# Hand-synchronised fp32 recommender kernel: clamped bag gather and mean, fuse layer, and a two-pass hi/lo float32r projection

A Trainium2 kernel in raw Bass, reviewed for correctness before it was run.

## The reference

~~~python
import numpy as np
import jax
import jax.numpy as jnp
def _softmax(x, axis=-1):
    return jax.nn.softmax(x, axis=axis)
def _gelu(x):
    return jax.nn.gelu(x, approximate=True)
def _silu(x):
    return jax.nn.silu(x)
def _sigmoid(x):
    return jax.nn.sigmoid(x)
def _layernorm(x, axis=-1, eps=1e-05):
    m = jnp.mean(x, axis=axis, keepdims=True)
    v = jnp.var(x, axis=axis, keepdims=True)
    return (x - m) / jnp.sqrt(v + eps)
def _scatter_add(tgt, idx, src, axis=0):
    return tgt.at[idx].add(src)
def _segment_sum(src, seg, n):
    return jax.ops.segment_sum(src, seg, n)
kernel_name = 'mk_rec_standalone_d1_rec_r8_3043a9'
def setup_inputs(seed: int=0):
    np.random.seed(seed)
    _w = jnp.asarray
    def _rec_inputs():
        import jax
        import jax.numpy as jnp
        _rk = jax.random.key(seed)
        r_user_rep = -0.000928989 + 1.00043 * jax.random.normal(jax.random.fold_in(_rk, 1), (1024, 512), jnp.float32)
        r_indices = jnp.stack([jax.random.randint(jax.random.fold_in(jax.random.fold_in(_rk, 2), 0), (1024,), 55, 99965, jnp.int32), jax.random.randint(jax.random.fold_in(jax.random.fold_in(_rk, 2), 1), (1024,), 48, 12496, jnp.int32), jax.random.randint(jax.random.fold_in(jax.random.fold_in(_rk, 2), 2), (1024,), 45, 99915, jnp.int32), jax.random.randint(jax.random.fold_in(jax.random.fold_in(_rk, 2), 3), (1024,), 60, 99946, jnp.int32), jax.random.randint(jax.random.fold_in(jax.random.fold_in(_rk, 2), 4), (1024,), 7, 99948, jnp.int32), jax.random.randint(jax.random.fold_in(jax.random.fold_in(_rk, 2), 5), (1024,), 33, 99999, jnp.int32), jax.random.randint(jax.random.fold_in(jax.random.fold_in(_rk, 2), 6), (1024,), 75, 99987, jnp.int32), jax.random.randint(jax.random.fold_in(jax.random.fold_in(_rk, 2), 7), (1024,), 20, 99950, jnp.int32), jax.random.randint(jax.random.fold_in(jax.random.fold_in(_rk, 2), 8), (1024,), 14, 99970, jnp.int32), jax.random.randint(jax.random.fold_in(jax.random.fold_in(_rk, 2), 9), (1024,), 36, 99989, jnp.int32), jax.random.randint(jax.random.fold_in(jax.random.fold_in(_rk, 2), 10), (1024,), 4, 99993, jnp.int32), jax.random.randint(jax.random.fold_in(jax.random.fold_in(_rk, 2), 11), (1024,), 56, 99973, jnp.int32), jax.random.randint(jax.random.fold_in(jax.random.fold_in(_rk, 2), 12), (1024,), 15, 99974, jnp.int32), jax.random.randint(jax.random.fold_in(jax.random.fold_in(_rk, 2), 13), (1024,), 97, 99986, jnp.int32), jax.random.randint(jax.random.fold_in(jax.random.fold_in(_rk, 2), 14), (1024,), 23, 99998, jnp.int32), jax.random.randint(jax.random.fold_in(jax.random.fold_in(_rk, 2), 15), (1024,), 57, 99994, jnp.int32), jax.random.randint(jax.random.fold_in(jax.random.fold_in(_rk, 2), 16), (1024,), 6, 12495, jnp.int32), jax.random.randint(jax.random.fold_in(jax.random.fold_in(_rk, 2), 17), (1024,), 1, 12469, jnp.int32), jax.random.randint(jax.random.fold_in(jax.random.fold_in(_rk, 2), 18), (1024,), 24, 99879, jnp.int32), jax.random.randint(jax.random.fold_in(jax.random.fold_in(_rk, 2), 19), (1024,), 200, 99973, jnp.int32), jax.random.randint(jax.random.fold_in(jax.random.fold_in(_rk, 2), 20), (1024,), 89, 12495, jnp.int32), jax.random.randint(jax.random.fold_in(jax.random.fold_in(_rk, 2), 21), (1024,), 68, 99881, jnp.int32), jax.random.randint(jax.random.fold_in(jax.random.fold_in(_rk, 2), 22), (1024,), 2, 99901, jnp.int32), jax.random.randint(jax.random.fold_in(jax.random.fold_in(_rk, 2), 23), (1024,), 74, 12479, jnp.int32), jax.random.randint(jax.random.fold_in(jax.random.fold_in(_rk, 2), 24), (1024,), 53, 99950, jnp.int32), jax.random.randint(jax.random.fold_in(jax.random.fold_in(_rk, 2), 25), (1024,), 69, 99982, jnp.int32), jax.random.randint(jax.random.fold_in(jax.random.fold_in(_rk, 2), 26), (1024,), 175, 99910, jnp.int32), jax.random.randint(jax.random.fold_in(jax.random.fold_in(_rk, 2), 27), (1024,), 135, 99953, jnp.int32), jax.random.randint(jax.random.fold_in(jax.random.fold_in(_rk, 2), 28), (1024,), 19, 99994, jnp.int32), jax.random.randint(jax.random.fold_in(jax.random.fold_in(_rk, 2), 29), (1024,), 122, 99955, jnp.int32), jax.random.randint(jax.random.fold_in(jax.random.fold_in(_rk, 2), 30), (1024,), 8, 99927, jnp.int32), jax.random.randint(jax.random.fold_in(jax.random.fold_in(_rk, 2), 31), (1024,), 13, 99979, jnp.int32), jax.random.randint(jax.random.fold_in(jax.random.fold_in(_rk, 2), 32), (1024,), 120, 99930, jnp.int32), jax.random.randint(jax.random.fold_in(jax.random.fold_in(_rk, 2), 33), (1024,), 5, 99972, jnp.int32), jax.random.randint(jax.random.fold_in(jax.random.fold_in(_rk, 2), 34), (1024,), 81, 99879, jnp.int32), jax.random.randint(jax.random.fold_in(jax.random.fold_in(_rk, 2), 35), (1024,), 2, 99958, jnp.int32), jax.random.randint(jax.random.fold_in(jax.random.fold_in(_rk, 2), 36), (1024,), 2, 99998, jnp.int32), jax.random.randint(jax.random.fold_in(jax.random.fold_in(_rk, 2), 37), (1024,), 57, 99983, jnp.int32), jax.random.randint(jax.random.fold_in(jax.random.fold_in(_rk, 2), 38), (1024,), 63, 99987, jnp.int32), jax.random.randint(jax.random.fold_in(jax.random.fold_in(_rk, 2), 39), (1024,), 35, 99956, jnp.int32), jax.random.randint(jax.random.fold_in(jax.random.fold_in(_rk, 2), 40), (1024,), 1, 12490, jnp.int32), jax.random.randint(jax.random.fold_in(jax.random.fold_in(_rk, 2), 41), (1024,), 27, 99969, jnp.int32), jax.random.randint(jax.random.fold_in(jax.random.fold_in(_rk, 2), 42), (1024,), 0, 12495, jnp.int32), jax.random.randint(jax.random.fold_in(jax.random.fold_in(_rk, 2), 43), (1024,), 25, 99926, jnp.int32), jax.random.randint(jax.random.fold_in(jax.random.fold_in(_rk, 2), 44), (1024,), 28, 99839, jnp.int32), jax.random.randint(jax.random.fold_in(jax.random.fold_in(_rk, 2), 45), (1024,), 5, 99986, jnp.int32), jax.random.randint(jax.random.fold_in(jax.random.fold_in(_rk, 2), 46), (1024,), 20, 99986, jnp.int32), jax.random.randint(jax.random.fold_in(jax.random.fold_in(_rk, 2), 47), (1024,), 4, 99981, jnp.int32), jax.random.randint(jax.random.fold_in(jax.random.fold_in(_rk, 2), 48), (1024,), 55, 99954, jnp.int32), jax.random.randint(jax.random.fold_in(jax.random.fold_in(_rk, 2), 49), (1024,), 21, 99978, jnp.int32)], axis=1)
        return (r_user_rep, r_indices)
    r_user_rep, r_indices = _rec_inputs()
    def _L0_rec_setup():
        import jax, jax.numpy as jnp
        import numpy as np
        key = jax.random.key(seed)
        ks = jax.random.split(key, 6)
        B, K, V, H = (256, 50, 12500, 512)
        return {'user_rep': jax.random.normal(ks[0], (B, H), dtype=jnp.float32), 'indices': jax.random.randint(ks[1], (B, K), 0, V, dtype=jnp.int64), 'item_embeddings': jax.random.normal(ks[2], (V, H), dtype=jnp.float32), 'W_fuse': jax.random.normal(ks[3], (2 * H, H), dtype=jnp.float32) * (1.0 / np.sqrt(2 * H)), 'b_fuse': jnp.zeros((H,), dtype=jnp.float32), 'W_proj': jax.random.normal(ks[4], (H, V), dtype=jnp.float32) * (1.0 / np.sqrt(H)), 'b_proj': jnp.zeros((V,), dtype=jnp.float32)}
    _L0_rec_all = _L0_rec_setup()
    _L0_rec_in = {k: v for k, v in _L0_rec_all.items() if k in ('item_embeddings', 'W_fuse', 'b_fuse', 'W_proj', 'b_proj')}
    del _L0_rec_all
    return {'r_user_rep': r_user_rep, 'r_indices': r_indices, 'L0_rec_item_embeddings': _L0_rec_in['item_embeddings'], 'L0_rec_W_fuse': _L0_rec_in['W_fuse'], 'L0_rec_b_fuse': _L0_rec_in['b_fuse'], 'L0_rec_W_proj': _L0_rec_in['W_proj'], 'L0_rec_b_proj': _L0_rec_in['b_proj']}
def reference(r_user_rep, r_indices, L0_rec_item_embeddings, L0_rec_W_fuse, L0_rec_b_fuse, L0_rec_W_proj, L0_rec_b_proj):
    import jax
    import jax.numpy as jnp
    def _L0_rec_ref(user_rep, indices, item_embeddings, W_fuse, b_fuse, W_proj, b_proj):
        import jax, jax.numpy as jnp
        import numpy as np
        retrieved = jnp.mean(item_embeddings[indices], axis=1)
        fused_input = jnp.concatenate([user_rep, retrieved], axis=1)
        fused_rep = fused_input @ W_fuse + b_fuse
        logits = fused_rep @ W_proj + b_proj
        return logits
    y = _L0_rec_ref(r_user_rep, r_indices, L0_rec_item_embeddings, L0_rec_W_fuse, L0_rec_b_fuse, L0_rec_W_proj, L0_rec_b_proj)
    return y
_drawn_inputs = setup_inputs
def setup_inputs(seed=0):
    import zlib
    import numpy as np
    out = dict(_drawn_inputs(seed))
    spreads = {'L0_rec_b_fuse': (0.0, 0.1), 'L0_rec_b_proj': (0.0, 0.1)}
    factors = {}
    for name, (base, spread) in spreads.items():
        noise = np.random.default_rng([zlib.crc32(name.encode()), seed]).standard_normal(out[name].shape)
        drawn = base * np.exp(spread * noise) if base else spread * noise
        out[name] = jnp.asarray(drawn.astype(out[name].dtype))
    for name, factor in factors.items():
        out[name] = (out[name] * factor).astype(out[name].dtype)
    return out
~~~

## The kernel

A first version; none has passed the check yet.

The kernel clamps each user's 50 item indices and counts the hits on the last row. It sorts the rest so that 24 masked indirect gathers per block of 128 users cover the bag, with a slow path for overflow. The bag sum is transposed and scaled, pushed through the fuse weights and added to a precomputed user part. The projection splits both operands into float32r high and low parts and accumulates three products per K tile. It walks 25 column chunks twice, for 3 and then 5 user blocks, while the bags of blocks 3 to 7 are summed during the first pass.

~~~python
import concourse.bass as bass
from concourse import mybir
from contextlib import ExitStack
P = 128
USERS, BAG, H, V = 1024, 50, 512, 12500
BLOCKS = USERS // P
KT = H // P
CHUNK = 500
CHUNKS = V // CHUNK
SLOTS = 5
ROUNDS = CHUNKS // SLOTS
GROUP = (3, 5)
BANKS = 5
FAST = 24
RING = 8
LAST = V - 1
ACCS = 2
SUM_STEPS = 2 + FAST + 1
AHEAD = 2
REPLACED = -1.0e9
def program(nc, user_t, indices, items, w_fuse, b_fuse, w_proj, b_proj, out):
    f32, f32r, i32 = mybir.dt.float32, mybir.dt.float32r, mybir.dt.int32
    ALU, ACT, AX = mybir.AluOpType, mybir.ActivationFunctionType, mybir.AxisListType
    w_view = w_proj.rearrange("(t p) n -> p t n", p=P)
    ctx = ExitStack()
    with ctx:
        def sb(name, shape, dt=f32):
            return ctx.enter_context(nc.sbuf_tensor(name, shape, dt))
        def sem(name):
            return ctx.enter_context(nc.semaphore(name))
        chunk_bytes, fused_bytes = KT * CHUNK * 4, KT * USERS * 4
        arena = sb("arena", [P, (SLOTS * chunk_bytes + fused_bytes) // 4])
        at = nc.lookup_mloc(arena).addr
        w_raw = nc.alloc_sbuf_tensor_at("w_raw", [P, SLOTS, KT, CHUNK], f32, offset=at)
        w_lo = nc.alloc_sbuf_tensor_at("w_lo", [P, SLOTS, KT, CHUNK], f32r, offset=at)
        user_part = nc.alloc_sbuf_tensor_at("user_part", [P, KT, USERS], f32, offset=at + SLOTS * chunk_bytes)
        fused_lo = nc.alloc_sbuf_tensor_at("fused_lo", [P, KT, USERS], f32r, offset=at + SLOTS * chunk_bytes)
        w_hi = sb("w_hi", [P, SLOTS, KT, CHUNK], f32r)
        fused_hi = sb("fused_hi", [P, KT, USERS], f32r)
        bias = sb("bias", [P, SLOTS, CHUNK])
        stage = sb("stage", [P, BANKS, CHUNK])
        rows = sb("rows", [P, RING, H])
        spill_row = sb("spill_row", [P, H])
        acc = sb("acc", [P, ACCS, H])
        bag = sb("bag", [P, H])
        mean_t = sb("mean_t", [P, H])
        fused = sb("fused", [P, KT, P])
        wf = sb("wf", [P, 2 * KT, H])
        bf = sb("bf", [P, KT])
        ut = sb("ut", [P, KT, USERS])
        last_row = sb("last_row", [P, H])
        raw_index = sb("raw_index", [P, BLOCKS, BAG], i32)
        wrap = sb("wrap", [P, BLOCKS, BAG])
        key = sb("key", [P, BLOCKS, BAG])
        top = sb("top", [P, BLOCKS, FAST])
        index = sb("index", [P, BLOCKS, FAST], i32)
        mask = sb("mask", [P, BLOCKS, FAST])
        rest_index = sb("rest_index", [P, BLOCKS, BAG], i32)
        rest_mask = sb("rest_mask", [P, BLOCKS, BAG])
        n_last = sb("n_last", [P, BLOCKS])
        now_index = sb("now_index", [P, 2, FAST], i32)
        now_mask = sb("now_mask", [P, FAST])
        spill_index = sb("spill_index", [P, 1], i32)
        spill_mask = sb("spill_mask", [P, 1])
        rest_max = sb("rest_max", [P, 1])
        rest_any = sb("rest_any", [P, 1])
        ones = sb("ones", [P, 1])
        spills = sb("spills", [1, 1], i32)
        ident = sb("ident", [P, P])
        bank = [ctx.enter_context(nc.psum_tensor(f"bank{n}", [P, 512], f32)) for n in range(8)]
        ps_mean, ps_fused, ps_flag = bank[BANKS], bank[BANKS + 1], bank[BANKS + 2]
        index_in, last_in, weights_in = sem("index_in"), sem("last_in"), sem("weights_in")
        w_in = [sem(f"w_in{s}") for s in range(SLOTS)]
        w_hi_done, w_lo_done = sem("w_hi_done"), sem("w_lo_done")
        row_in = [sem(f"row_in{r}") for r in range(RING)]
        vec_step = sem("vec_step")
        zeroed, ident_done, ones_done = sem("zeroed"), sem("ident_done"), sem("ones_done")
        index_now = sem("index_now")
        rest_flagged, flag_summed, flag_ready = sem("rest_flagged"), sem("flag_summed"), sem("flag_ready")
        asked, store_asked = sem("asked"), sem("store_asked")
        spill_closed = sem("spill_closed")
        spill_named, spill_in, spill_added = sem("spill_named"), sem("spill_in"), sem("spill_added")
        user_done, user_kept = sem("user_done"), sem("user_kept")
        bag_turned, mean_ready = sem("bag_turned"), sem("mean_ready")
        fuse_done, fused_ready, fused_hi_done, fused_lo_done = (
            sem("fuse_done"), sem("fused_ready"), sem("fused_hi_done"), sem("fused_lo_done"))
        unit_done = sem("unit_done")
        evacuated = [sem(f"evacuated{k}") for k in range(BANKS)]
        stored = [sem(f"stored{k}") for k in range(BANKS)]
        def flat(t):
            return t[:, :, :].rearrange("p b k -> p (b k)")
        def units(j, g):
            first = sum(GROUP[:g])
            for m in range(GROUP[g]):
                u = j * GROUP[g] + m
                yield first + m, u
        def uses(i, u, g):
            return (SLOTS * GROUP[0] * ROUNDS // BANKS if g else 0) + i * (SLOTS * GROUP[g] // BANKS) + u // BANKS
        def unit_number(i, u, g):
            return (SLOTS * GROUP[0] * ROUNDS if g else 0) + i * (SLOTS * GROUP[g]) + u
        block = ctx.enter_context(nc.Block())
        @block.sync
        def _(sp):
            sp.dma_start(raw_index[:, :, :], indices.rearrange("(b p) k -> p b k", p=P)).then_inc(index_in, 16)
            sp.dma_start(last_row[:, :], items[LAST:V, :].to_broadcast([P, H])).then_inc(last_in, 16)
            sp.dma_start(wf[:, :, :], w_fuse.rearrange("(t p) n -> p t n", p=P)).then_inc(weights_in, 16)
            sp.dma_start(ut[:, :, :], user_t.rearrange("(t p) n -> p t n", p=P)).then_inc(weights_in, 16)
            with nc.allow_non_contiguous_dma(reason="512 biases, once"):
                sp.dma_start(bf[:, :], b_fuse.rearrange("(t p) -> p t", p=P)).then_inc(weights_in, 16)
            def load(slot, chunk_start):
                sp.dma_start(w_raw[:, slot, :, :], w_view[:, :, bass.ds(chunk_start, CHUNK)]).then_inc(w_in[slot], 16)
                sp.dma_start(bias[:, slot, :],
                             b_proj[:, bass.ds(chunk_start, CHUNK)].to_broadcast([P, CHUNK])).then_inc(w_in[slot], 16)
            def store(i, j, g):
                for b, u in units(j, g):
                    k = u % BANKS
                    sp.wait_ge(evacuated[k], uses(i, u, g) + 1)
                    sp.sem_inc(store_asked, 1)
                    sp.dma_start(out[b * P:(b + 1) * P, bass.ds(i * (SLOTS * CHUNK) + j * CHUNK, CHUNK)],
                                 stage[:, k, :]).then_inc(stored[k], 16)
            def body(i, g, then):
                for j in range(SLOTS):
                    slot = (j + SLOTS - 1) % SLOTS
                    if j == 0:
                        load(slot, i * (SLOTS * CHUNK) + slot * CHUNK)
                    elif then is not None:
                        load(slot, then * (SLOTS * CHUNK) + slot * CHUNK)
                    store(i, j, g)
            for slot in range(SLOTS - 1):
                load(slot, slot * CHUNK)
            with sp.Fori(0, ROUNDS - 1) as i:
                body(i, 0, i + 1)
            body(ROUNDS - 1, 0, 0)
            with sp.Fori(0, ROUNDS - 1) as i:
                body(i, 1, i + 1)
            body(ROUNDS - 1, 1, None)
            for k in range(BANKS):
                sp.wait_ge(stored[k], 16 * (BLOCKS * CHUNKS // BANKS))
        @block.gpsimd
        def _(pool):
            pool.memset(ident[:, :], 0.0).then_inc(zeroed, 1)
            pool.memset(ones[:, :], 1.0).then_inc(ones_done, 1)
            pool.wait_ge(zeroed, 1)
            pool.affine_select(out=ident[:, :], in_=ident[:, :], compare_op=ALU.not_equal, fill=1.0,
                               base=0, pattern=[[-1, P]], channel_multiplier=1).then_inc(ident_done, 1)
            bound = pool.to_reg(LAST - 1)
            def fetch(into, entry, done):
                pool.sem_inc(asked, 1)
                pool.indirect_dma_start(into, None, items, bass.IndirectOffsetOnAxis(entry, 0),
                                        bounds_check=bound, oob_is_err=False).then_inc(done, 16)
            def fetch_block(b, half):
                pool.tensor_copy(now_index[:, half, :], flat(index)[:, bass.ds(b * FAST, FAST)]).then_inc(index_now, 1)
                pool.wait_ge(index_now, b + 1)
                for j in range(FAST):
                    if j < RING:
                        pool.wait_ge(vec_step, SORT_STEPS + b * SUM_STEPS - RING + j)
                    else:
                        pool.wait_ge(vec_step, SORT_STEPS + b * SUM_STEPS + 2 + j - RING + 1)
                    fetch(rows[:, j % RING, :], now_index[:, half, j:j + 1], row_in[j % RING])
                pool.wait_ge(flag_ready, 1)
                spill = pool.value_load(spills[0:1, 0:1], min_val=0, max_val=1)
                with pool.If(spill):
                    with pool.Fori(0, BAG) as c:
                        pool.wait_ge(spill_named, b * BAG + c + 1)
                        fetch(spill_row[:, :], spill_index[:, 0:1], spill_in)
            pool.wait_ge(vec_step, SORT_STEPS)
            with pool.Fori(0, BLOCKS // 2) as i:
                fetch_block(2 * i, 0)
                fetch_block(2 * i + 1, 1)
        @block.scalar
        def _(act):
            def split_hi(slot, use):
                act.wait_ge(w_in[slot], 32 * (use + 1))
                nc.scalar.activation(w_hi[:, slot, :, :], w_raw[:, slot, :, :], ACT.Copy).then_inc(w_hi_done, 1)
            def fuse(b):
                act.wait_ge(bag_turned, b + 1)
                nc.scalar.activation(mean_t[:, :], ps_mean[:, :], ACT.Copy, scale=1.0 / BAG).then_inc(mean_ready, 1)
                act.wait_ge(fused_ready, b + 1)
                nc.scalar.activation(fused_hi[:, :, bass.ds(b * P, P)], fused[:, :, :], ACT.Copy).then_inc(fused_hi_done, 1)
            act.wait_ge(weights_in, 48)
            for t in range(KT):
                for half in range(2):
                    n = 2 * t + half
                    act.wait_ge(user_done, n + 1)
                    nc.scalar.activation(user_part[:, t, half * 512:half * 512 + 512], bank[n][:, :], ACT.Identity,
                                         bias=bf[:, t:t + 1]).then_inc(user_kept, 1)
            for slot in range(AHEAD):
                split_hi(slot, 0)
            with act.Fori(0, GROUP[0]) as b:
                fuse(b)
            def body(i, g, ahead=SLOTS):
                for j in range(ahead):
                    slot = (j + AHEAD) % SLOTS
                    split_hi(slot, i + g * ROUNDS + (j + AHEAD) // SLOTS)
                if g == 0:
                    fuse(i + GROUP[0])
            with act.Fori(0, ROUNDS) as i:
                body(i, 0)
            with act.Fori(0, ROUNDS - 1) as i:
                body(i, 1)
            body(ROUNDS - 1, 1, SLOTS - AHEAD)
        @block.tensor
        def _(pe):
            pe.wait_ge(weights_in, 48)
            for t in range(KT):
                for half in range(2):
                    n = 2 * t + half
                    for k in range(KT):
                        mm = nc.tensor.matmul(bank[n][:, :], wf[:, k, t * P:(t + 1) * P],
                                              ut[:, k, half * 512:half * 512 + 512], start=k == 0, stop=k == KT - 1)
                    mm.then_inc(user_done, 1)
            pe.wait_ge(user_kept, 2 * KT)
            pe.wait_ge(rest_flagged, 1)
            pe.wait_ge(ones_done, 1)
            nc.tensor.matmul(ps_flag[0:1, 0:1], rest_any[:, :], ones[:, :], start=True, stop=True).then_inc(flag_summed, 1)
            pe.wait_ge(ident_done, 1)
            def turn_bag(b):
                pe.wait_ge(vec_step, SORT_STEPS + (b + 1) * SUM_STEPS)
                pe.wait_ge(mean_ready, b)
                for t in range(KT):
                    mm = nc.tensor.transpose(ps_mean[:, t * P:(t + 1) * P], bag[:, t * P:(t + 1) * P], ident[:, :])
                mm.then_inc(bag_turned, 1)
            def fuse(b):
                pe.wait_ge(mean_ready, b + 1)
                pe.wait_ge(fused_ready, b)
                for t in range(KT):
                    for k in range(KT):
                        mm = nc.tensor.matmul(ps_fused[:, t * P:(t + 1) * P], wf[:, KT + k, t * P:(t + 1) * P],
                                              mean_t[:, k * P:(k + 1) * P], start=k == 0, stop=k == KT - 1)
                mm.then_inc(fuse_done, 1)
            with pe.Fori(0, GROUP[0]) as b:
                turn_bag(b)
                fuse(b)
            def unit(i, j, b, u, g):
                k = u % BANKS
                pe.wait_ge(evacuated[k], uses(i, u, g))
                for t in range(KT):
                    hi, lo = fused_hi[:, t, b * P:(b + 1) * P], fused_lo[:, t, b * P:(b + 1) * P]
                    nc.tensor.matmul(bank[k][:, 0:CHUNK], hi, w_hi[:, j, t, :], start=t == 0, stop=False)
                    nc.tensor.matmul(bank[k][:, 0:CHUNK], hi, w_lo[:, j, t, :], start=False, stop=False)
                    mm = nc.tensor.matmul(bank[k][:, 0:CHUNK], lo, w_hi[:, j, t, :], start=False, stop=t == KT - 1)
                return mm
            def body(i, g):
                for j in range(SLOTS):
                    pe.wait_ge(w_lo_done, (i + g * ROUNDS) * SLOTS + j + 1)
                    last_chunk = g == 0 and j == SLOTS - 1
                    if last_chunk:
                        turn_bag(i + GROUP[0])
                    for b, u in units(j, g):
                        unit(i, j, b, u, g).then_inc(unit_done, 1)
                        if last_chunk and b == 0:
                            fuse(i + GROUP[0])
            pe.wait_ge(fused_lo_done, GROUP[0])
            with pe.Fori(0, ROUNDS) as i:
                body(i, 0)
            pe.wait_ge(fused_lo_done, BLOCKS)
            with pe.Fori(0, ROUNDS) as i:
                body(i, 1)
        @block.vector
        def _(dve):
            steps = [0]
            def step(instruction):
                steps[0] += 1
                instruction.then_inc(vec_step, 1)
                return steps[0]
            v = nc.vector
            step(v.memset(rows[:, :, :], 0.0))
            step(v.memset(spill_row[:, :], 0.0))
            dve.wait_ge(index_in, 16)
            n = step(v.tensor_scalar(wrap[:, :, :], raw_index[:, :, :], 0.0, float(V), ALU.is_lt, ALU.mult))
            dve.wait_ge(vec_step, n)
            n = step(v.tensor_tensor(key[:, :, :], raw_index[:, :, :], wrap[:, :, :], ALU.add))
            dve.wait_ge(vec_step, n)
            n = step(v.tensor_scalar(key[:, :, :], key[:, :, :], 0.0, float(LAST), ALU.max, ALU.min))
            dve.wait_ge(vec_step, n)
            n = step(v.tensor_scalar(key[:, :, :], key[:, :, :], -1.0, None, ALU.mult))
            dve.wait_ge(vec_step, n)
            n = step(v.tensor_scalar(wrap[:, :, :], key[:, :, :], -float(LAST), None, ALU.is_equal))
            dve.wait_ge(vec_step, n)
            step(v.tensor_reduce(n_last[:, :], wrap[:, :, :], AX.X, ALU.add))
            for e in range(0, FAST, 8):
                for b in range(BLOCKS):
                    n = step(v.max(top[:, b, e:e + 8], key[:, b, :]))
                dve.wait_ge(vec_step, n)
                for b in range(BLOCKS):
                    n = step(v.match_replace(key[:, b, :], top[:, b, e:e + 8], key[:, b, :], REPLACED))
                dve.wait_ge(vec_step, n)
            step(v.tensor_scalar(index[:, :, :], top[:, :, :], -1.0, None, ALU.mult))
            step(v.tensor_scalar(mask[:, :, :], top[:, :, :], -float(LAST), None, ALU.is_gt))
            step(v.tensor_scalar(rest_index[:, :, :], key[:, :, :], -1.0, None, ALU.mult))
            n = step(v.tensor_scalar(rest_mask[:, :, :], key[:, :, :], -float(LAST), None, ALU.is_gt))
            dve.wait_ge(vec_step, n)
            assert steps[0] == SORT_STEPS
            v.tensor_reduce(rest_any[:, :], rest_mask[:, :, :], AX.XY, ALU.max).then_inc(rest_flagged, 1)
            dve.wait_ge(flag_summed, 1)
            v.tensor_scalar(spills[0:1, 0:1], ps_flag[0:1, 0:1], 1.0, None, ALU.min).then_inc(flag_ready, 1)
            dve.wait_ge(flag_ready, 1)
            spill = dve.value_load(spills[0:1, 0:1], min_val=0, max_val=1)
            def sum_start(b):
                done = SORT_STEPS + b * SUM_STEPS
                dve.wait_ge(vec_step, done)
                v.tensor_copy(now_mask[:, :], flat(mask)[:, bass.ds(b * FAST, FAST)]).then_inc(vec_step, 1)
                v.tensor_scalar(acc[:, 0, :], last_row[:, :], n_last[:, bass.ds(b, 1)], None, ALU.mult).then_inc(vec_step, 1)
            def add_row(b, j):
                done = SORT_STEPS + b * SUM_STEPS + 2
                dve.wait_ge(vec_step, done + max(0, j - 1))
                dve.wait_ge(row_in[j % RING], 16 * (b * (FAST // RING) + j // RING + 1))
                part, row, m = acc[:, j % ACCS, :], rows[:, j % RING, :], now_mask[:, j:j + 1]
                if j == 1:
                    v.tensor_scalar(part, row, m, None, ALU.mult).then_inc(vec_step, 1)
                else:
                    v.scalar_tensor_tensor(part, row, m, part, ALU.mult, ALU.add).then_inc(vec_step, 1)
            def sum_end(b):
                done = SORT_STEPS + b * SUM_STEPS + 2 + FAST
                with dve.If(spill):
                    with dve.Fori(0, BAG) as c:
                        dve.wait_ge(vec_step, done)
                        dve.wait_ge(spill_added, 3 * (b * BAG + c))
                        v.tensor_copy(spill_mask[:, :], flat(rest_mask)[:, bass.ds(b * BAG + c, 1)]).then_inc(spill_added, 1)
                        v.tensor_copy(spill_index[:, :], flat(rest_index)[:, bass.ds(b * BAG + c, 1)]).then_inc(spill_named, 1)
                        dve.wait_ge(spill_in, 16 * (b * BAG + c + 1))
                        dve.wait_ge(spill_added, 3 * (b * BAG + c) + 1)
                        v.scalar_tensor_tensor(acc[:, 0, :], spill_row[:, :], spill_mask[:, :], acc[:, 0, :],
                                               ALU.mult, ALU.add).then_inc(spill_added, 2)
                    dve.wait_ge(spill_added, 3 * (b + 1) * BAG)
                    dve.sem_inc(spill_closed, 1)
                dve.wait_ge(vec_step, done)
                dve.wait_ge(bag_turned, b)
                v.tensor_tensor(bag[:, :], acc[:, 0, :], acc[:, 1, :], ALU.add).then_inc(vec_step, 1)
            def fuse_add(b):
                dve.wait_ge(fuse_done, b + 1)
                dve.wait_ge(fused_hi_done, b)
                dve.wait_ge(fused_lo_done, b)
                v.tensor_tensor(fused[:, :, :], ps_fused[:, :].rearrange("p (t u) -> p t u", t=KT),
                                user_part[:, :, bass.ds(b * P, P)], ALU.add).then_inc(fused_ready, 1)
            def fuse_lo(b):
                dve.wait_ge(fused_hi_done, b + 1)
                dve.wait_ge(fused_ready, b + 1)
                v.tensor_tensor(fused_lo[:, :, bass.ds(b * P, P)], fused[:, :, :],
                                fused_hi[:, :, bass.ds(b * P, P)].bitcast(f32), ALU.subtract).then_inc(fused_lo_done, 1)
            def split_lo(i, slot):
                dve.wait_ge(w_hi_done, i * SLOTS + slot + 1)
                v.tensor_tensor(w_lo[:, slot, :, :], w_raw[:, slot, :, :],
                                w_hi[:, slot, :, :].bitcast(f32), ALU.subtract).then_inc(w_lo_done, 1)
            def evacuate(i, j, u, g):
                k = u % BANKS
                dve.wait_ge(unit_done, unit_number(i, u, g) + 1)
                dve.wait_ge(stored[k], 16 * uses(i, u, g))
                v.tensor_tensor(stage[:, k, :], bank[k][:, 0:CHUNK], bias[:, j, :], ALU.add).then_inc(evacuated[k], 1)
            dve.wait_ge(last_in, 16)
            dve.wait_ge(user_kept, 2 * KT)
            for slot in range(AHEAD):
                split_lo(0, slot)
            with dve.Fori(0, GROUP[0]) as b:
                sum_start(b)
                for j in range(FAST):
                    add_row(b, j)
                sum_end(b)
                fuse_add(b)
                fuse_lo(b)
            def body(i, g, ahead=SLOTS):
                b = i + GROUP[0]
                for j in range(SLOTS):
                    if j < ahead:
                        split_lo(i + g * ROUNDS + (j + AHEAD) // SLOTS, (j + AHEAD) % SLOTS)
                    if g == 0 and j < SLOTS - 1:
                        per = FAST // (SLOTS - 1)
                        if j == 0:
                            sum_start(b)
                        for r in range(j * per, (j + 1) * per):
                            add_row(b, r)
                        if j == SLOTS - 2:
                            sum_end(b)
                    for m, (_, u) in enumerate(units(j, g)):
                        evacuate(i, j, u, g)
                        if g == 0 and j == SLOTS - 1 and m == 1:
                            fuse_add(b)
                    if g == 0 and j == SLOTS - 1:
                        fuse_lo(b)
            with dve.Fori(0, ROUNDS) as i:
                body(i, 0)
            with dve.Fori(0, ROUNDS - 1) as i:
                body(i, 1)
            body(ROUNDS - 1, 1, SLOTS - AHEAD)
SORT_STEPS = 2 + 6 + FAST // 8 * 2 * BLOCKS + 4
def kernel(r_user_rep, r_indices, L0_rec_item_embeddings, L0_rec_W_fuse, L0_rec_b_fuse, L0_rec_W_proj, L0_rec_b_proj):
    import numpy as np
    import concourse.bacc as bacc
    from concourse.bass_utils import run_bass_kernel_spmd
    nc = bacc.Bacc("TRN2", target_bir_lowering=False, num_devices=1)
    given = {
        "user_t": np.ascontiguousarray(np.asarray(r_user_rep).T),
        "indices": np.ascontiguousarray(r_indices),
        "items": np.ascontiguousarray(L0_rec_item_embeddings),
        "w_fuse": np.ascontiguousarray(L0_rec_W_fuse),
        "b_fuse": np.ascontiguousarray(L0_rec_b_fuse),
        "w_proj": np.ascontiguousarray(L0_rec_W_proj),
        "b_proj": np.ascontiguousarray(L0_rec_b_proj).reshape(1, V),
    }
    args = [nc.dram_tensor(name, a.shape, mybir.dt.from_np(a.dtype), kind="ExternalInput").ap()
            for name, a in given.items()]
    out = nc.dram_tensor("out", (USERS, V), mybir.dt.float32, kind="ExternalOutput").ap()
    program(nc, *args, out)
    got = run_bass_kernel_spmd(nc, [given], core_ids=[0])
    return got.results[0]["out"]
~~~

## The check

The check is the build for the chip, then a run in the instruction-level simulator with its race detector on. The run must end, and the outputs must be finite and agree with the reference within bounds. The ways it can end:

A. it passes
B. a data race: two accesses to the same memory (SBUF, PSUM or DRAM) that nothing orders, a PSUM bank conflict among them
C. a semaphore race: a wait that different increments can meet, or an increment or clear that is not ordered with a wait and can change what the wait sees
D. deadlock or hang: instructions wait on each other for ever, whether the build finds the cycle, the simulator stops, or the run times out
E. NaN or inf turns up in an output or on the way
F. wrong values: finite, but they differ from the reference by more than the check allows
G. a read of memory that was never written or still holds another tile's data, or an access out of bounds
H. the build refuses the kernel: no space, an operand or instruction that the hardware rules do not allow, or a check of the builder such as low-precision accumulation
I. the chip stops the program with an error

## The review, before the run

**Weight slots.** `w_raw` and `w_lo` share addresses.
- The order is load, `split_hi` (waits `32 * (use + 1)`), `split_lo` (waits `w_hi_done`), PE (waits `w_lo_done`), then evacuation.
- SP reloads slot j-1 only after `store(i, j-1, g)` has waited on `evacuated[k]` for every unit of that chunk. This covers PE reads of `w_hi`/`w_lo` and DVE reads of `bias`.
- Slot 4 is loaded at j=0, after the previous round's last store. The hand-over `body(ROUNDS - 1, 0, 0)` reloads slots 0 to 3 for pass two.
- ACT and DVE use the same chunk order, so `i * SLOTS + slot + 1` matches. The tails stop at `SLOTS - AHEAD`, giving 50 splits. Safe.

**Banks and stage.** Pass one has 75 units, 15 per bank; pass two has 125, 25 per bank.
- `uses` starts pass two at 15 and `unit_number` at 75. The final wait is 16*40, matching 200 units over 5 banks.
- PE waits for earlier evacuations and DVE waits `stored[k]`. Only one store per `k` is in flight.

**Row ring.** SORT_STEPS = 2+6+48+4 = 60, matching the assert, and a block adds 2+24+1 = 27.
- Slot j of block b was last read by row 16+j of block b-1, step 60+27b-8+j, exactly the wait. For j≥8 the wait is the step of row j-8.
- `row_in` reaches 16*(3b + j//8 + 1), one fetch per slot at a time.
- `now_index` halves are reused after two blocks. By then Pool has seen row 23 of block b-2 summed, so those gathers have landed.

**DVE on itself.** `add_row` waits for row j-2, which suits two accumulators. Sort stages, `now_mask`, `bag` and `fused` all have waits.

**Fuse path.**
- `ps_mean`: `mean_ready` ≥ b before rewriting. `ps_fused`: `fused_ready` ≥ b.
- `mean_t`: ACT has already seen `fused_ready` for b-1.
- `fused_lo` overlays `user_part`, but block b is overwritten only after `fuse_add(b)`. PE reads other blocks' columns while block i+3 is written; the bytes are disjoint.

**Deadlock.** At j=4 PE turns the bag, runs unit 0, fuses, then runs units 1 and 2. DVE evacuates two units, then calls `fuse_add`. ACT's last two splits need only chunks 0 and 1 evacuated. The first three blocks run sequentially. No cycle found.

**Semaphores.** Each has one producing engine or DMA queue. Totals of 48 and 32 require every DMA in the set. `asked`, `store_asked` and `spill_closed` are never waited on.

**Values.** Seven columns are always in range and 43 are at about 12.5%, so a mean of 12.4 and a deviation near 2.2.
- More than 24 hits in any of 1024 rows has a chance of about 0.002, so the spill branch stays cold.
- Padding carries index 12499 above bound 12498 and is skipped. Its mask is 0 and `rows` was zeroed, so 0 times stale data is finite. `n_last` counts every clamped hit.
- Dropping lo*lo costs about the square of the float32r rounding. Mean and fuse run in fp32.

**PSUM flags.** Groups sharing a bank run one after another. Under the Trainium skill's "PSUM — Partial Sum Buffer", a starting matmul clears bits and leaves data, so finished columns survive. Every PSUM read covers written columns only.

**Space.** The total is about 207,600 bytes per partition. The skill's SBUF page gives about 208 KiB (212,992 bytes) usable. PSUM takes exactly eight banks.

**Least trust.** `n_last[:, bass.ds(b, 1)]` is a per-partition scalar at a register-held offset. The other masks are first copied to fixed places (`now_mask`, `spill_mask`). If pointer scalars must be static, the build refuses it. Next come the overlaid allocations through `alloc_sbuf_tensor_at`, then a race detector that might use bounding ranges on the strided `fused_hi`/`fused_lo` slices. No shown line proves any of these wrong.

Chances: A 0.63, B 0.08, C 0.04, D 0.03, E 0.01, F 0.05, G 0.03, H 0.12, I 0.01.

Forecast: A.

## The result

The version passed the check.

## Why

The pass agrees with the counts below, all read from the code. No earlier try and no run with a part left out is shown, so each "slip" is an inference and was not run.

**Weight slots.** `w_raw` and `w_lo` lie at one address.
- DVE overwrites `w_raw` only after `dve.wait_ge(w_hi_done, i * SLOTS + slot + 1)`, so ACT has finished reading it. Dropping that wait would let `split_lo` race `split_hi`.
- SP refills slot j-1 at step j, after `store(i, j-1, g)` has waited for every unit of that chunk with `sp.wait_ge(evacuated[k], uses(i, u, g) + 1)`. This covers PE's weight reads and DVE's bias reads.
- ACT and DVE split in the same chunk order, 2 + 25 + 20 + 3 = 50 times each.

**Row ring.** Row r of block b ends at step 60 + 27b + 2 + r + 1.
- Slot j was last read by row 16 + j of block b-1, which is step 60 + 27b - 8 + j. The code waits for exactly `SORT_STEPS + b * SUM_STEPS - RING + j`.
- For j of 8 and above, the wait is the step of row j-8. One less in either wait would let a gather land on a row still being summed.

**Index buffer.** When Pool copies block b's indices, it has seen only row 15 of block b-1 summed. The last eight gathers of b-1 may still be in flight. `now_index` has two halves, and the half being rewritten belongs to block b-2, whose 24 rows are all summed. With one half this order would be missing.

**Accumulators.** `dve.wait_ge(vec_step, done + max(0, j - 1))` is, from row 2 on, the step of row j-2, the last writer of the same half of `acc`; rows 0 and 1 wait for the two steps of `sum_start`.

**Banks and stage.** Each bank has 15 uses in pass one and 25 in pass two. `uses` starts pass two at 15 and the final wait is for 16 * 40. A wrong start in `uses` would let PE overwrite a bank before evacuation, or make it wait for ever.

**Fuse overlay.** `fused_lo` replaces `user_part` block by block. `fuse_lo(b)` waits `fused_ready` at b + 1, and `fuse_add(b)` is the last reader of that part. PE reads other users' columns meanwhile.

**Progress.** In the last chunk of a pass-one round, PE runs unit 0, `fuse`, then units 1 and 2. DVE evacuates two units before `fuse_add`. The bag was finished at j = 3, before PE's `turn_bag`. ACT's last two splits need only chunks 0 and 1 evacuated.

**Values.** Clamped hits are counted in `n_last`. Padding carries index 12499, above the bound 12498, and mask 0. `rows` is zeroed before any gather, so a skipped row multiplies finite data by 0. Without that memset, a row skipped in a slot not yet filled would leave NaN there in the simulator for `add_row` to read, and a mask of 0 does not make that finite.

**Space.** The declarations add up to a little over 207,000 bytes per partition, under the roughly 208 KiB the Trainium skill's "SBUF — State Buffer" gives. Without the overlay, 56,384 more bytes would not fit.

**Not settled.** By the review's estimate the inputs call for the spill branch with a chance of about 0.002, and nothing shows that it ran. Nothing shows how much each of the three projection products adds to the accuracy, or whether `asked`, `store_asked` and `spill_closed`, which nobody waits on, are needed.

## On a chip

No chip run is shown. Left open are how float32r operands round on silicon, and whether a gather with skipped rows leaves the old data and still gives its full completion count. This rests on what the code depends on, not on a skill page that casts doubt on it.

## The review in hindsight

The forecast was right. What decided it was matching each reuse to a numbered step: "Slot j of block b was last read by row 16+j of block b-1, step 60+27b-8+j, exactly the wait", and the same kind of count for the weight slots and for `uses`. The deadlock part also followed PE, DVE and ACT through the last chunk in code order.

The place it trusted least, `n_last[:, bass.ds(b, 1)]` as a per-partition scalar at a register-held offset, was accepted by the build. The overlaid allocations and the strided `fused_hi`/`fused_lo` slices raised no complaint either. It rightly kept these as doubts and did not turn them into the forecast.

Two places were closed lightly. The spill branch was set aside because it "stays cold", without walking its counts. Walked out, they hold: `spill_added` gains 3 per entry, and the next entry is named only after the previous row is added. The float32r error was called "about the square of the float32r rounding" without a number, so the numerics rested on the form of the split.

## What to carry to other kernels

In a hand-synchronised ring, number every step of the consumer and check that each refill waits for at least the step of the slot's last reader, across block and pass boundaries too. Check small side buffers, such as gather indices, by the same count, because transfers already issued can still be reading them. Where two tensors share an address, name the last reader of the old contents and find the wait that orders it before the first write of the new. Walk a data-dependent branch on its own, since a passing run may never have entered it.
